# Full post-LN transformer layer in one hand-synchronised kernel: causal attention, layernorm, dense-evaluated top-1 MoE and second layernorm, one batch row per core

A Trainium2 kernel in raw Bass for eight cores, reviewed for correctness before it was run.

## The reference

~~~python
import numpy as np
import jax
import jax.numpy as jnp
def _softmax(x, axis=-1):
    return jax.nn.softmax(x, axis=axis)
def _gelu(x):
    return jax.nn.gelu(x, approximate=True)
def _silu(x):
    return jax.nn.silu(x)
def _sigmoid(x):
    return jax.nn.sigmoid(x)
def _layernorm(x, axis=-1, eps=1e-5):
    m = jnp.mean(x, axis=axis, keepdims=True)
    v = jnp.var(x, axis=axis, keepdims=True)
    return (x - m) / jnp.sqrt(v + eps)
def _scatter_add(tgt, idx, src, axis=0):
    return tgt.at[idx].add(src)
def _segment_sum(src, seg, n):
    return jax.ops.segment_sum(src, seg, n)
kernel_name = 'mk_seq_postln_d1_jaxref_1024_d004fa'
def setup_inputs(seed: int = 0):
    np.random.seed(seed)
    _w = jnp.asarray
    def _L0_attn_setup():
        import jax, jax.numpy as jnp
        import numpy as np
        B, S, D, H, A = (2, 2048, 1024, 16, 64)
        INIT_STD = 0.02
        key = jax.random.key(seed)
        ks = jax.random.split(key, 5)
        return {'residual': jax.random.normal(ks[0], (B, S, D), dtype=jnp.float32), 'Wq': jax.random.normal(ks[1], (H, D, A), dtype=jnp.float32) * INIT_STD, 'Wk': jax.random.normal(ks[2], (H, D, A), dtype=jnp.float32) * INIT_STD, 'Wv': jax.random.normal(ks[3], (H, D, A), dtype=jnp.float32) * INIT_STD, 'Wo': jax.random.normal(ks[4], (H, A, D), dtype=jnp.float32) * INIT_STD, 'bq': jnp.zeros((H, A), dtype=jnp.float32), 'bk': jnp.zeros((H, A), dtype=jnp.float32), 'bv': jnp.zeros((H, A), dtype=jnp.float32), 'bo': jnp.zeros((D,), dtype=jnp.float32)}
    _L0_attn_in = _L0_attn_setup()
    def _L0_ffn_setup():
        import jax, jax.numpy as jnp
        import numpy as np
        B, S, H, F, E = (2, 2048, 1024, 4096, 8)
        key = jax.random.key(seed)
        ks = jax.random.split(key, 4)
        x = jax.random.normal(ks[0], (B, S, H), dtype=jnp.float32)
        w_router = jax.random.normal(ks[1], (H, E), dtype=jnp.float32) * 0.02
        w1 = jax.random.normal(ks[2], (E, H, F), dtype=jnp.float32) * 0.02
        b1 = jnp.zeros((E, F), dtype=jnp.float32)
        w2 = jax.random.normal(ks[3], (E, F, H), dtype=jnp.float32) * 0.02
        b2 = jnp.zeros((E, H), dtype=jnp.float32)
        return {'x': x, 'w_router': w_router, 'w1': w1, 'b1': b1, 'w2': w2, 'b2': b2}
    _L0_ffn_in = _L0_ffn_setup()
    _d = {
        "L0_attn_residual": _L0_attn_in["residual"],
        "L0_attn_Wq": _L0_attn_in["Wq"],
        "L0_attn_Wk": _L0_attn_in["Wk"],
        "L0_attn_Wv": _L0_attn_in["Wv"],
        "L0_attn_Wo": _L0_attn_in["Wo"],
        "L0_attn_bq": _L0_attn_in["bq"],
        "L0_attn_bk": _L0_attn_in["bk"],
        "L0_attn_bv": _L0_attn_in["bv"],
        "L0_attn_bo": _L0_attn_in["bo"],
        "L0_ffn_w_router": _L0_ffn_in["w_router"],
        "L0_ffn_w1": _L0_ffn_in["w1"],
        "L0_ffn_b1": _L0_ffn_in["b1"],
        "L0_ffn_w2": _L0_ffn_in["w2"],
        "L0_ffn_b2": _L0_ffn_in["b2"],
    }
    _x0 = _d["L0_attn_residual"]
    _d["L0_attn_residual"] = jax.random.normal(jax.random.fold_in(jax.random.key(seed), 1), (8, 2048, 1024), dtype=_x0.dtype)
    del _x0
    return _d
def reference(L0_attn_residual, L0_attn_Wq, L0_attn_Wk, L0_attn_Wv, L0_attn_Wo, L0_attn_bq, L0_attn_bk, L0_attn_bv, L0_attn_bo, L0_ffn_w_router, L0_ffn_w1, L0_ffn_b1, L0_ffn_w2, L0_ffn_b2):
    def _L0_attn_ref(residual, Wq, Wk, Wv, Wo, bq, bk, bv, bo):
        import jax, jax.numpy as jnp
        import numpy as np
        B, S, D, H, A = (2, 2048, 1024, 16, 64)
        INIT_STD = 0.02
        q = jnp.einsum('bsd,hda->bhsa', residual, Wq) + bq[None, :, None, :]
        k = jnp.einsum('bsd,hda->bhsa', residual, Wk) + bk[None, :, None, :]
        v = jnp.einsum('bsd,hda->bhsa', residual, Wv) + bv[None, :, None, :]
        scale = 1.0 / jnp.sqrt(jnp.float32(q.shape[-1]))
        scores = jnp.einsum('bhsa,bhta->bhst', q, k) * scale
        s = scores.shape[-1]
        causal = jnp.tril(jnp.ones((s, s), dtype=bool))
        masked = jnp.where(causal, scores, jnp.float32(-100000.0))
        pattern = jax.nn.softmax(masked, axis=-1)
        z = jnp.einsum('bhst,bhta->bshа'.replace('а', 'a'), pattern, v)
        out = jnp.einsum('bsha,had->bsd', z, Wo) + bo
        return out
    def _L0_ffn_ref(x, w_router, w1, b1, w2, b2):
        import jax, jax.numpy as jnp
        import numpy as np
        B, S, H, F, E = (2, 2048, 1024, 4096, 8)
        Bs, Ss, Hs = x.shape
        n_experts = w1.shape[0]
        logits = jnp.einsum('bsh,he->bse', x, w_router)
        probs = jax.nn.softmax(logits, axis=-1)
        sel = jnp.argmax(probs, axis=-1)
        wgt = jnp.take_along_axis(probs, sel[..., None], axis=-1)[..., 0]
        xt = x.reshape(-1, Hs)
        sel_t = sel.reshape(-1)
        wgt_t = wgt.reshape(-1)
        out = jnp.zeros_like(xt)
        for e in range(n_experts):
            h = jax.nn.relu(xt @ w1[e] + b1[e])
            y = h @ w2[e] + b2[e]
            m = (sel_t == e).astype(xt.dtype) * wgt_t
            out = out + m[:, None] * y
        return out.reshape(Bs, Ss, Hs)
    x = L0_attn_residual
    x = _layernorm(x + _L0_attn_ref(x, L0_attn_Wq, L0_attn_Wk, L0_attn_Wv, L0_attn_Wo, L0_attn_bq, L0_attn_bk, L0_attn_bv, L0_attn_bo), axis=-1)
    x = _layernorm(x + _L0_ffn_ref(x, L0_ffn_w_router, L0_ffn_w1, L0_ffn_b1, L0_ffn_w2, L0_ffn_b2), axis=-1)
    return x
~~~

## The kernel

A first version; none has passed the check yet.

Each of eight cores computes one 2048-token sequence through attention, residual layernorm, an eight-expert top-1 MoE and a second layernorm. Matmul operands are bf16 with fp32 PSUM accumulation; residuals, softmax statistics and layernorm stay in fp32. One byte arena is carved into views reused from phase to phase, and within a block cross-engine dependencies, and same-engine ones off PE, carry an explicit semaphore. While attention runs, the GpSimd and sync queues convert the expert weights to bf16 in DRAM, so the FFN streams half the bytes.

~~~python
import numpy as np
from contextlib import ExitStack
import concourse.bass as bass
import concourse.mybir as mybir
from concourse.bass_utils import run_bass_kernel_spmd
F32 = mybir.dt.float32
BF16 = mybir.dt.bfloat16
AF = mybir.ActivationFunctionType
ALU = mybir.AluOpType
AX = mybir.AxisListType
S, Dm, NH, HA, FF, EX = 2048, 1024, 16, 64, 4096, 8
NDC, NHC, NTC, NFC, NTT, NG = 8, 8, 16, 32, 4, 4
AR_BYTES = 204288
def build_nc():
    nc = bass.Bass("TRN2", target_bir_lowering=False)
    x_h = nc.dram_tensor("x", [S, Dm], F32, kind="ExternalInput")
    wq_h = nc.dram_tensor("wq", [NH, Dm, HA], F32, kind="ExternalInput")
    wk_h = nc.dram_tensor("wk", [NH, Dm, HA], F32, kind="ExternalInput")
    wv_h = nc.dram_tensor("wv", [NH, Dm, HA], F32, kind="ExternalInput")
    wo_h = nc.dram_tensor("wo", [NH, HA, Dm], F32, kind="ExternalInput")
    bq_h = nc.dram_tensor("bq", [NH, HA], F32, kind="ExternalInput")
    bk_h = nc.dram_tensor("bk", [NH, HA], F32, kind="ExternalInput")
    bv_h = nc.dram_tensor("bv", [NH, HA], F32, kind="ExternalInput")
    bo_h = nc.dram_tensor("bo", [1, Dm], F32, kind="ExternalInput")
    wr_h = nc.dram_tensor("wr", [Dm, EX], F32, kind="ExternalInput")
    w1_h = nc.dram_tensor("w1", [EX, Dm, FF], F32, kind="ExternalInput")
    b1_h = nc.dram_tensor("b1", [EX, FF], F32, kind="ExternalInput")
    w2_h = nc.dram_tensor("w2", [EX, FF, Dm], F32, kind="ExternalInput")
    b2_h = nc.dram_tensor("b2", [EX, Dm], F32, kind="ExternalInput")
    out_h = nc.dram_tensor("out", [S, Dm], F32, kind="ExternalOutput")
    w1b_h = nc.dram_tensor("w1b", [EX, Dm, FF], BF16, kind="Internal")
    w2b_h = nc.dram_tensor("w2b", [EX, FF, Dm], BF16, kind="Internal")
    ctx = ExitStack()
    ar = ctx.enter_context(nc.sbuf_tensor("arena", [128, AR_BYTES], mybir.dt.uint8))
    def V(off, dtype, *dims):
        n = int(np.prod(dims)) * mybir.dt.size(dtype)
        assert off % 64 == 0 and off + n <= AR_BYTES, (off, n)
        ap = ar[:, off:off + n].bitcast(dtype)
        if len(dims) > 1:
            names = " ".join(f"d{i}" for i in range(len(dims)))
            kw = {f"d{i}": dims[i] for i in range(len(dims) - 1)}
            ap = ap.rearrange(f"p ({names}) -> p {names}", **kw)
        return ap
    O_IDB, O_IDF, O_MADD = 0, 256, 768
    O_BQS, O_BKS, O_B1S, O_WRB = 1280, 1344, 1408, 2432
    O_PROBS, O_M, O_SM = 2560, 2624, 2752
    O_STX, O_STW, O_STW2 = 4800, 12992, 21184
    O_STXB, O_S1 = 29376, 33472
    D0 = 41664
    O_QT, O_KT, O_VT = D0, D0 + 32768, D0 + 65536
    O_XT0, O_WSL = D0 + 98304, D0 + 131072
    O_PT, O_ZT = D0 + 98304, D0 + 114688
    O_WO, O_X1 = D0 + 98304, D0
    O_XT1, O_HT, O_ACC, O_W1B = D0 + 65536, D0 + 73728, D0 + 106496, D0 + 122880
    identb = V(O_IDB, BF16, 128)
    identf = V(O_IDF, F32, 128)
    madd = V(O_MADD, F32, 128)
    bq_s = V(O_BQS, F32, 8)
    bk_s = V(O_BKS, F32, 8)
    b1s = V(O_B1S, F32, EX, 32)
    wr_bf = V(O_WRB, BF16, 8, 8)
    probs = V(O_PROBS, F32, 8)
    Mw = V(O_M, F32, 4, 8)
    def SM(i):
        return V(O_SM + 64 * i, F32, 1)
    smax, ssum, srr, pmax = SM(0), SM(1), SM(2), SM(3)
    lsum, lsq, lmean, lvar = SM(4), SM(5), SM(6), SM(7)
    lrstd, lnmb, epsb, lm2, llog = SM(8), SM(9), SM(10), SM(11), SM(12)
    xstage = V(O_STX, F32, 2, 1024)
    wstage = V(O_STW, F32, 4, 1024)
    xbstage = V(O_STXB, BF16, 2, 1024)
    s1buf = V(O_S1, F32, 2, 1024)
    QT = V(O_QT, BF16, 8, 2048)
    KT = V(O_KT, BF16, 8, 2048)
    Vtm = V(O_VT, BF16, 16, 1024)
    XT0 = V(O_XT0, BF16, 8, 2048)
    Wslot = V(O_WSL, BF16, 8, 1024)
    PTg = V(O_PT, BF16, 16, 512)
    ZT = V(O_ZT, BF16, 8, 2048)
    P_bf = V(O_STX, BF16, 2048)
    P_sb = V(O_STW2, F32, 2048)
    Wo_bf = V(O_WO, BF16, 8, 1024)
    x1 = V(O_X1, F32, 16, 1024)
    XT1 = V(O_XT1, BF16, 8, 512)
    HT = V(O_HT, BF16, 32, 512)
    acc = V(O_ACC, F32, 4, 1024)
    W1R = V(O_W1B, BF16, 4, 8, 512)
    W2bf = V(O_STXB, BF16, 2, 1024)
    W2bf2 = V(D0 + 155648, BF16, 2, 1024)
    w2slot = [W2bf[:, 0, :], W2bf[:, 1, :], W2bf2[:, 0, :], W2bf2[:, 1, :]]
    cv_buf = [V(O_STW, BF16, 2048), V(O_STW + 4096, BF16, 2048),
              V(O_S1, BF16, 2048), V(O_S1 + 4096, BF16, 2048)]
    ones_row = ctx.enter_context(nc.sbuf_tensor("ones_row", [1, 128], BF16))
    bv_row = ctx.enter_context(nc.sbuf_tensor("bv_row", [1, Dm], BF16))
    bo_row = ctx.enter_context(nc.sbuf_tensor("bo_row", [1, Dm], BF16))
    b2s = ctx.enter_context(nc.sbuf_tensor("b2s", [EX, Dm], BF16))
    MT_bf = ctx.enter_context(nc.sbuf_tensor("MT_bf", [EX, 512], BF16))
    bstage = ctx.enter_context(nc.sbuf_tensor("bstage", [32, 128], F32))
    def sem(name):
        return nc.alloc_semaphore(name=name)
    w1b_p = w1b_h.ap().rearrange("e (dc p) f -> e p dc f", p=128)
    x_t = x_h.ap().rearrange("(n p) d -> n p d", p=128)
    out_t = out_h.ap().rearrange("(n p) d -> n p d", p=128)
    wq_p = wq_h.ap().rearrange("h d a -> d h a")
    wk_p = wk_h.ap().rearrange("h d a -> d h a")
    wv_p = wv_h.ap().rearrange("h d a -> d h a")
    wo_p = wo_h.ap().rearrange("h a d -> (h a) d")
    wr_p = wr_h.ap().rearrange("(c p) e -> p c e", p=128)
    bq_p = bq_h.ap().rearrange("(g y) a -> g (y a)", g=8)
    bk_p = bk_h.ap().rearrange("(g y) a -> g (y a)", g=8)
    bv_p = bv_h.ap().rearrange("h a -> (h a)").unsqueeze(0)
    b1_p = b1_h.ap().rearrange("e (p c) -> e p c", p=32)
    s_const, s_rows = sem("const_done"), sem("bias_rows_loaded")
    s_xld = [sem("x_loaded0"), sem("x_loaded1")]
    s_xcast, s_xtr, s_xev = sem("x_cast"), sem("x_transposed"), sem("xT_evacuated")
    s_bld, s_btr, s_bev = sem("b_loaded"), sem("b_transposed"), sem("b_evacuated")
    s_wrld, s_wrc = sem("wr_loaded"), sem("wr_cast")
    ps0 = ExitStack()
    ps_x = [ps0.enter_context(nc.psum_tensor(f"ps_x{i}", [128, 512], BF16)) for i in range(2)]
    ps_bias = ps0.enter_context(nc.psum_tensor("ps_bias", [128, 32], F32))
    bias_src = [(bq_p, 8), (bk_p, 8)] + [(b1_p[e], 32) for e in range(EX)]
    bias_dst = [(bq_s, 0.125), (bk_s, 1.0)] + [(b1s[:, e, :], 1.0) for e in range(EX)]
    with nc.Block() as blk:
        @blk.gpsimd
        def _(g):
            g.memset(identb[:, :], 0.0)
            g.memset(identf[:, :], 0.0)
            g.memset(madd[:, :], 0.0)
            g.memset(ones_row[:, :], 1.0)
            g.memset(epsb[:, :], 1e-5).then_inc(s_const, 1)
            g.wait_ge(s_const, 1)
            g.affine_select(identb[:, :], identb[:, :], [[-1, 128]], ALU.not_equal,
                            1.0, base=0, channel_multiplier=1)
            g.affine_select(identf[:, :], identf[:, :], [[-1, 128]], ALU.not_equal,
                            1.0, base=0, channel_multiplier=1)
            g.affine_select(madd[:, :], madd[:, :], [[-1, 128]], ALU.is_ge, -100000.0,
                            base=0, channel_multiplier=1).then_inc(s_const, 1)
            g.dma_start(bv_row[:, :], bv_p).then_inc(s_rows, 16)
            g.dma_start(bo_row[:, :], bo_h[0:1, :]).then_inc(s_rows, 16)
            g.dma_start(b2s[:, :], b2_h[:, :]).then_inc(s_rows, 16)
            g.wait_ge(s_rows, 48)
        @blk.sync
        def _(s):
            for tc in range(NTC):
                if tc >= 2:
                    s.wait_ge(s_xcast, tc - 1)
                s.dma_start(xstage[:, tc % 2, :], x_t[tc]).then_inc(s_xld[tc % 2], 16)
            s.dma_start(wstage[:, 0, 0:64].rearrange("p (c e) -> p c e", c=8),
                        wr_p).then_inc(s_wrld, 16)
            for j, (src, rows) in enumerate(bias_src):
                if j > 0:
                    s.wait_ge(s_btr, j)
                s.dma_start(bstage[0:rows, :], src).then_inc(s_bld, 16)
        @blk.vector
        def _(v):
            for tc in range(NTC):
                v.wait_ge(s_xld[tc % 2], 16 * (tc // 2 + 1))
                if tc >= 2:
                    v.wait_ge(s_xtr, 2 * (tc - 1))
                v.tensor_copy(xbstage[:, tc % 2, :], xstage[:, tc % 2, :]).then_inc(s_xcast, 1)
            v.wait_ge(s_wrld, 16)
            v.tensor_copy(wr_bf[:, :, :].rearrange("p c e -> p (c e)"),
                          wstage[:, 0, 0:64]).then_inc(s_wrc, 1)
            v.wait_ge(s_wrc, 1)
        @blk.tensor
        def _(t):
            t.wait_ge(s_const, 2)
            for tc in range(NTC):
                t.wait_ge(s_xcast, tc + 1)
                for pk in range(2):
                    if tc > 0:
                        t.wait_ge(s_xev, 2 * (tc - 1) + pk + 1)
                    for j in range(4):
                        dc = pk * 4 + j
                        ii = t.transpose(ps_x[pk][:, j * 128:(j + 1) * 128],
                                         xbstage[:, tc % 2, dc * 128:(dc + 1) * 128],
                                         identb[:, :])
                    ii.then_inc(s_xtr, 1)
            for j, (_, rows) in enumerate(bias_src):
                t.wait_ge(s_bld, 16 * (j + 1))
                if j > 0:
                    t.wait_ge(s_bev, j)
                t.transpose(ps_bias[:, 0:rows], bstage[0:rows, :],
                            identf[0:rows, 0:rows]).then_inc(s_btr, 1)
        @blk.scalar
        def _(a):
            for tc in range(NTC):
                for pk in range(2):
                    a.wait_ge(s_xtr, 2 * tc + pk + 1)
                    a.copy(XT0[:, pk * 4:(pk + 1) * 4, tc * 128:(tc + 1) * 128],
                           ps_x[pk][:, :].rearrange("p (a b) -> p a b", a=4)).then_inc(s_xev, 1)
            for j, (dst, scale) in enumerate(bias_dst):
                a.wait_ge(s_btr, j + 1)
                a.activation(dst, ps_bias[:, 0:bias_src[j][1]], AF.Identity, bias=0.0,
                             scale=scale).then_inc(s_bev, 1)
            a.wait_ge(s_bev, len(bias_dst))
    ps0.close()
    s_wld = [sem(f"w_loaded{i}") for i in range(4)]
    s_wcast, s_qkmm, s_qkev = sem("w_cast"), sem("qk_mm"), sem("qk_evacuated")
    s_vmm, s_vev = sem("v_mm"), sem("v_evacuated")
    ps1 = ExitStack()
    ps_qk = ps1.enter_context(nc.psum_tensor("ps_qk", [128, 4, 512], F32))
    ps_v = ps1.enter_context(nc.psum_tensor("ps_v", [128, 1024], F32))
    with nc.Block() as blk:
        @blk.sync
        def _(s):
            for wi, src in enumerate((wq_p, wk_p, wv_p)):
                for dc in range(NDC):
                    n = wi * 8 + dc
                    if n >= 4:
                        s.wait_ge(s_wcast, n - 3)
                    s.dma_start(wstage[:, dc % 4, :].rearrange("p (h a) -> p h a", h=16),
                                src[dc * 128:(dc + 1) * 128]).then_inc(s_wld[dc % 4], 16)
        @blk.vector
        def _(v):
            for wi in range(3):
                if wi > 0:
                    v.wait_ge(s_qkmm, 32 * wi)
                for dc in range(NDC):
                    n = wi * 8 + dc
                    v.wait_ge(s_wld[dc % 4], 16 * (n // 4 + 1))
                    v.tensor_copy(Wslot[:, dc, :], wstage[:, dc % 4, :]).then_inc(s_wcast, 1)
            for tc in range(NTC):
                v.wait_ge(s_vmm, tc + 1)
                v.tensor_copy(Vtm[:, tc, :], ps_v[:, :]).then_inc(s_vev, 1)
            v.wait_ge(s_vev, NTC)
        @blk.tensor
        def _(t):
            for wi in range(2):
                t.wait_ge(s_wcast, 8 * (wi + 1))
                for c in range(NHC):
                    for st in range(4):
                        n = wi * 32 + c * 4 + st
                        if n >= 4:
                            t.wait_ge(s_qkev, n - 3)
                        for dc in range(NDC):
                            ii = t.matmul(ps_qk[:, st, :], Wslot[:, dc, c * 128:(c + 1) * 128],
                                          XT0[:, dc, st * 512:(st + 1) * 512],
                                          start=(dc == 0), stop=(dc == NDC - 1))
                        ii.then_inc(s_qkmm, 1)
            t.wait_ge(s_wcast, 24)
            for tc in range(NTC):
                if tc > 0:
                    t.wait_ge(s_vev, tc)
                for half in range(2):
                    sl = ps_v[:, half * 512:(half + 1) * 512]
                    for dc in range(NDC):
                        t.matmul(sl, XT0[:, dc, tc * 128:(tc + 1) * 128],
                                 Wslot[:, dc, half * 512:(half + 1) * 512],
                                 start=(dc == 0), stop=False)
                    ii = t.matmul(sl, ones_row[:, :], bv_row[:, half * 512:(half + 1) * 512],
                                  start=False, stop=True)
                ii.then_inc(s_vmm, 1)
        @blk.scalar
        def _(a):
            for wi, (dst, scale, bias) in enumerate(((QT, 0.125, bq_s), (KT, 1.0, bk_s))):
                for c in range(NHC):
                    for st in range(4):
                        a.wait_ge(s_qkmm, wi * 32 + c * 4 + st + 1)
                        a.activation(dst[:, c, st * 512:(st + 1) * 512], ps_qk[:, st, :],
                                     AF.Identity, bias=bias[:, c:c + 1],
                                     scale=scale).then_inc(s_qkev, 1)
            a.wait_ge(s_qkev, 64)
    ps1.close()
    s_sc, s_tr, s_av = sem("scores_mm"), sem("p_transposed"), sem("av_mm")
    s_diag, s_max, s_rec, s_nrm = (sem("diag_masked"), sem("row_max"), sem("row_recip"),
                                   sem("p_normed"))
    s_full, s_exp, s_tev, s_zev = (sem("scores_copied"), sem("p_exp"), sem("pT_evacuated"),
                                   sem("zT_evacuated"))
    s_ptz = sem("pT_zeroed")
    s_cvi = [sem(f"cv_in{i}") for i in range(4)]
    s_cvo = [sem(f"cv_out{i}") for i in range(4)]
    ps2 = ExitStack()
    ps_sc = ps2.enter_context(nc.psum_tensor("ps_sc", [128, 2048], F32))
    ps_t = [ps2.enter_context(nc.psum_tensor(f"ps_t{i}", [128, 512], BF16)) for i in range(2)]
    ps_zt = ps2.enter_context(nc.psum_tensor("ps_zt", [128, 512], F32))
    cv_jobs = []
    for e in range(EX):
        for dc in range(NDC):
            for fh in range(2):
                cv_jobs.append((w1_h[e, dc * 128:(dc + 1) * 128, fh * 2048:(fh + 1) * 2048],
                                w1b_h[e, dc * 128:(dc + 1) * 128, fh * 2048:(fh + 1) * 2048]))
        for rc in range(FF // 128):
            cv_jobs.append((w2_h[e, rc * 128:(rc + 1) * 128, :],
                            w2b_h[e, rc * 128:(rc + 1) * 128, :]))
    NCV = len(cv_jobs)
    rows = [(g, h, q) for g in range(NG) for h in range(NH) for q in range(4)]
    def n_full(u):
        return u + 1 - min(16, u // 4 + 1)
    def n_packs(u):
        g, r = divmod(u, 64)
        return sum(64 * (k + 1) for k in range(g)) + r * (g + 1)
    with nc.Block() as blk:
        @blk.gpsimd
        def _(gp):
            for g in range(NG):
                for slot in range(4):
                    for tb in range(4 * g + slot + 1, 4 * g + 4):
                        ii = gp.memset(PTg[:, tb, slot * 128:(slot + 1) * 128], 0.0)
                ii.then_inc(s_ptz, 1)
            for i, (src, _) in enumerate(cv_jobs):
                if i >= 4:
                    gp.wait_ge(s_cvo[i % 4], 16 * (i // 4))
                gp.dma_start(cv_buf[i % 4][:, 0:src.shape[-1]], src).then_inc(s_cvi[i % 4], 16)
        @blk.sync
        def _(s):
            for i, (src, dst) in enumerate(cv_jobs):
                s.wait_ge(s_cvi[i % 4], 16 * (i // 4 + 1))
                s.dma_start(dst, cv_buf[i % 4][:, 0:src.shape[-1]]).then_inc(s_cvo[i % 4], 16)
            for i in range(4):
                s.wait_ge(s_cvo[i], 16 * (NCV // 4))
        @blk.tensor
        def _(t):
            last_pack = [-1, -1]
            def transposes(u):
                g, h, q = rows[u]
                t.wait_ge(s_nrm, u + 1)
                for pi in range(g + 1):
                    tb0 = 4 * pi
                    cnt = min(4, 4 * g + q + 1 - tb0)
                    ps = ps_t[pi % 2]
                    if last_pack[pi % 2] >= 0:
                        t.wait_ge(s_tev, last_pack[pi % 2] + 1)
                    for j in range(cnt):
                        ii = t.transpose(ps[:, j * 128:(j + 1) * 128],
                                         P_bf[:, (tb0 + j) * 128:(tb0 + j + 1) * 128],
                                         identb[:, :])
                    ii.then_inc(s_tr, 1)
                    last_pack[pi % 2] = n_packs(u) + pi
            def av(gh):
                g, h = divmod(gh, NH)
                p0 = (h % 2) * 64
                t.wait_ge(s_tev, n_packs(4 * gh + 4) if gh < 63 else n_packs(255) + 4)
                t.wait_ge(s_ptz, g + 1)
                if gh > 0:
                    t.wait_ge(s_zev, gh)
                for tb in range(4 * g + 4):
                    ii = t.matmul(ps_zt[p0:p0 + 64, :], Vtm[:, tb, h * 64:(h + 1) * 64],
                                  PTg[:, tb, :], start=(tb == 0), stop=(tb == 4 * g + 3),
                                  tile_position=((0, p0) if p0 else None))
                ii.then_inc(s_av, 1)
            for u, (g, h, q) in enumerate(rows):
                c, p0, tu = h // 2, (h % 2) * 64, (4 * g + q + 1) * 128
                if u > 0:
                    t.wait_ge(s_diag, u)
                    if n_full(u - 1) > 0:
                        t.wait_ge(s_full, n_full(u - 1))
                for lo in range(0, tu, 512):
                    hi = min(tu, lo + 512)
                    ii = t.matmul(ps_sc[:, lo:hi],
                                  QT[p0:p0 + 64, c, (4 * g + q) * 128:(4 * g + q + 1) * 128],
                                  KT[p0:p0 + 64, c, lo:hi], start=True, stop=True,
                                  tile_position=((p0, 0) if p0 else None))
                ii.then_inc(s_sc, 1)
                if q == 0:
                    if u > 0:
                        av(u // 4 - 1)
                else:
                    transposes(u - 1)
                if q == 3:
                    transposes(u)
            av(63)
        @blk.vector
        def _(v):
            for u, (g, h, q) in enumerate(rows):
                sf = (4 * g + q) * 128
                tu = sf + 128
                v.wait_ge(s_sc, u + 1)
                v.tensor_add(P_sb[:, sf:tu], ps_sc[:, sf:tu], madd[:, :]).then_inc(s_diag, 1)
                v.wait_ge(s_diag, u + 1)
                if sf > 0:
                    v.wait_ge(s_full, n_full(u))
                v.reduce_max(smax[:, :], P_sb[:, 0:tu], AX.X, negate=True).then_inc(s_max, 1)
                v.wait_ge(s_exp, u + 1)
                v.reciprocal(srr[:, :], ssum[:, :]).then_inc(s_rec, 1)
                v.wait_ge(s_rec, u + 1)
                v.tensor_scalar_mul(P_bf[:, 0:tu], P_bf[:, 0:tu],
                                    srr[:, 0:1]).then_inc(s_nrm, 1)
        @blk.scalar
        def _(a):
            def evacuate(u):
                g, h, q = rows[u]
                for pi in range(g + 1):
                    tb0 = 4 * pi
                    cnt = min(4, 4 * g + q + 1 - tb0)
                    a.wait_ge(s_tr, n_packs(u) + pi + 1)
                    a.copy(PTg[:, tb0:tb0 + cnt, q * 128:(q + 1) * 128],
                           ps_t[pi % 2][:, 0:cnt * 128].rearrange(
                               "p (a b) -> p a b", a=cnt)).then_inc(s_tev, 1)
            def z_out(gh):
                g, h = divmod(gh, NH)
                p0 = (h % 2) * 64
                a.wait_ge(s_av, gh + 1)
                a.copy(ZT[p0:p0 + 64, h // 2, g * 512:(g + 1) * 512],
                       ps_zt[p0:p0 + 64, :]).then_inc(s_zev, 1)
            for u, (g, h, q) in enumerate(rows):
                sf = (4 * g + q) * 128
                tu = sf + 128
                if sf > 0:
                    a.wait_ge(s_sc, u + 1)
                    a.wait_ge(s_diag, u + 1)
                    a.copy(P_sb[:, 0:sf], ps_sc[:, 0:sf]).then_inc(s_full, 1)
                if q == 0:
                    if u > 0:
                        z_out(u // 4 - 1)
                else:
                    evacuate(u - 1)
                a.wait_ge(s_max, u + 1)
                if u > 0:
                    a.wait_ge(s_tr, n_packs(u))
                a.activation(P_bf[:, 0:tu], P_sb[:, 0:tu], AF.Exp, bias=smax[:, 0:1],
                             scale=1.0, accum_out=ssum[:, :]).then_inc(s_exp, 1)
                if q == 3:
                    evacuate(u)
            z_out(63)
            a.wait_ge(s_zev, 64)
    ps2.close()
    s_wold = [sem(f"wo_loaded{i}") for i in range(4)]
    s_woc, s_omm, s_s1 = sem("wo_cast"), sem("o_mm"), sem("residual_added")
    s_xrl = [sem("xr_loaded0"), sem("xr_loaded1")]
    s_st, s_rstd, s_nmb, s_ln = (sem("ln_stat_step"), sem("ln_rstd"), sem("ln_shift"),
                                 sem("ln_done"))
    s_log = sem("ln_log")
    ps3 = ExitStack()
    ps_o = ps3.enter_context(nc.psum_tensor("ps_o", [128, 2, 1024], F32))
    def ln_stats(v, par, k):
        v.wait_ge(s_s1, k + 1)
        v.reduce_sum(lsum[:, :], s1buf[:, par, :], AX.X).then_inc(s_st, 1)
        v.scalar_tensor_tensor(s1buf[:, 1 - par, :], s1buf[:, par, :], 1.0, s1buf[:, par, :],
                               ALU.mult, ALU.mult, accum_out=lsq[:, :]).then_inc(s_st, 1)
        v.wait_ge(s_st, 6 * k + 2)
        v.tensor_scalar_mul(lmean[:, :], lsum[:, :], 1.0 / Dm).then_inc(s_st, 1)
        v.tensor_scalar_mul(lvar[:, :], lsq[:, :], 1.0 / Dm).then_inc(s_st, 1)
        v.wait_ge(s_st, 6 * k + 4)
        v.tensor_mul(lm2[:, :], lmean[:, :], lmean[:, :]).then_inc(s_st, 1)
        v.wait_ge(s_st, 6 * k + 5)
        v.tensor_sub(lvar[:, :], lvar[:, :], lm2[:, :]).then_inc(s_st, 1)
        v.wait_ge(s_rstd, k + 1)
        v.scalar_tensor_tensor(lnmb[:, :], lmean[:, :], -1.0, lrstd[:, :], ALU.mult,
                               ALU.mult).then_inc(s_nmb, 1)
    def ln_apply(a, par, dst, k):
        a.wait_ge(s_st, 6 * k + 6)
        a.activation(llog[:, :], lvar[:, :], AF.Ln, bias=epsb[:, 0:1],
                     scale=1.0).then_inc(s_log, 1)
        a.wait_ge(s_log, k + 1)
        a.activation(lrstd[:, :], llog[:, :], AF.Exp, bias=0.0, scale=-0.5).then_inc(s_rstd, 1)
        a.wait_ge(s_nmb, k + 1)
        a.activation(dst, s1buf[:, par, :], AF.Identity, bias=lnmb[:, 0:1],
                     scale=lrstd[:, 0:1]).then_inc(s_ln, 1)
    with nc.Block() as blk:
        @blk.sync
        def _(s):
            for c in range(NHC):
                if c >= 4:
                    s.wait_ge(s_woc, c - 3)
                s.dma_start(wstage[:, c % 4, :],
                            wo_p[c * 128:(c + 1) * 128, :]).then_inc(s_wold[c % 4], 16)
            for tc in range(NTC):
                if tc >= 2:
                    s.wait_ge(s_s1, tc - 1)
                s.dma_start(xstage[:, tc % 2, :], x_t[tc]).then_inc(s_xrl[tc % 2], 16)
        @blk.vector
        def _(v):
            for c in range(NHC):
                v.wait_ge(s_wold[c % 4], 16 * (c // 4 + 1))
                v.tensor_copy(Wo_bf[:, c, :], wstage[:, c % 4, :]).then_inc(s_woc, 1)
            for tc in range(NTC):
                v.wait_ge(s_omm, tc + 1)
                v.wait_ge(s_xrl[tc % 2], 16 * (tc // 2 + 1))
                if tc >= 2:
                    v.wait_ge(s_ln, tc - 1)
                v.tensor_add(s1buf[:, tc % 2, :], ps_o[:, tc % 2, :],
                             xstage[:, tc % 2, :]).then_inc(s_s1, 1)
                if tc > 0:
                    v.wait_ge(s_ln, tc)
                ln_stats(v, tc % 2, tc)
        @blk.tensor
        def _(t):
            t.wait_ge(s_woc, NHC)
            for tc in range(NTC):
                if tc >= 2:
                    t.wait_ge(s_s1, tc - 1)
                for half in range(2):
                    sl = ps_o[:, tc % 2, half * 512:(half + 1) * 512]
                    for c in range(NHC):
                        t.matmul(sl, ZT[:, c, tc * 128:(tc + 1) * 128],
                                 Wo_bf[:, c, half * 512:(half + 1) * 512],
                                 start=(c == 0), stop=False)
                    ii = t.matmul(sl, ones_row[:, :], bo_row[:, half * 512:(half + 1) * 512],
                                  start=False, stop=True)
                ii.then_inc(s_omm, 1)
        @blk.scalar
        def _(a):
            for tc in range(NTC):
                ln_apply(a, tc % 2, x1[:, tc, :], tc)
            a.wait_ge(s_ln, NTC)
    ps3.close()
    s_w1f = [sem(f"w1_loaded{i}") for i in range(4)]
    s_w2r = [sem(f"w2_loaded{i}") for i in range(4)]
    s_c1, s_t1, s_e1 = sem("x1_cast"), sem("x1_transposed"), sem("x1T_evacuated")
    s_rmm, s_rmx, s_rex, s_rst = (sem("router_mm"), sem("router_max"), sem("router_exp"),
                                  sem("router_step"))
    s_mt, s_mev, s_b2, s_b2e = (sem("m_transposed"), sem("mT_evacuated"), sem("b2_mm"),
                                sem("acc_begun"))
    s_hmm, s_hev, s_ymm, s_yev = (sem("h_mm"), sem("h_evacuated"), sem("y_mm"),
                                  sem("y_added"))
    s_out = [sem(f"out_stored{i}") for i in range(4)]
    for tt in range(NTT):
        ps4a = ExitStack()
        ps_x1 = [ps4a.enter_context(nc.psum_tensor(f"ps_x1{i}_{tt}", [128, 512], BF16))
                 for i in range(2)]
        ps_r = ps4a.enter_context(nc.psum_tensor(f"ps_r{tt}", [128, 8], F32))
        ps_mt = ps4a.enter_context(nc.psum_tensor(f"ps_mt{tt}", [8, 128], F32))
        ps_b2 = ps4a.enter_context(nc.psum_tensor(f"ps_b2{tt}", [128, 1024], F32))
        with nc.Block() as blk:
            @blk.sync
            def _(s):
                for k in range(2):
                    s.dma_start(W1R[:, k, :, :],
                                w1b_p[0, :, :, k * 512:(k + 1) * 512]).then_inc(s_w1f[k], 16)
            @blk.vector
            def _(v):
                for q in range(4):
                    tc = tt * 4 + q
                    if q >= 2:
                        v.wait_ge(s_t1, 2 * (tc - 1))
                    v.tensor_copy(xbstage[:, q % 2, :], x1[:, tc, :]).then_inc(s_c1, 1)
                    v.wait_ge(s_rmm, tc + 1)
                    v.reduce_max(smax[:, :], ps_r[:, :], AX.X, negate=True).then_inc(s_rmx, 1)
                    v.wait_ge(s_rex, tc + 1)
                    v.reciprocal(srr[:, :], ssum[:, :]).then_inc(s_rst, 1)
                    v.wait_ge(s_rst, 4 * tc + 1)
                    v.tensor_scalar_mul(probs[:, :], probs[:, :],
                                        srr[:, 0:1]).then_inc(s_rst, 1)
                    v.wait_ge(s_rst, 4 * tc + 2)
                    v.reduce_max(pmax[:, :], probs[:, :], AX.X).then_inc(s_rst, 1)
                    v.wait_ge(s_rst, 4 * tc + 3)
                    v.scalar_tensor_tensor(Mw[:, q, :], probs[:, :], pmax[:, 0:1], probs[:, :],
                                           ALU.is_equal, ALU.mult).then_inc(s_rst, 1)
                    v.wait_ge(s_b2, tc + 1)
                    if tt > 0:
                        v.wait_ge(s_out[q], 16 * tt)
                    v.tensor_copy(acc[:, q, :], ps_b2[:, :]).then_inc(s_b2e, 1)
                v.wait_ge(s_b2e, tt * 4 + 4)
            @blk.tensor
            def _(t):
                for q in range(4):
                    tc = tt * 4 + q
                    t.wait_ge(s_c1, tc + 1)
                    for pk in range(2):
                        if tc > 0:
                            t.wait_ge(s_e1, 2 * (tc - 1) + pk + 1)
                        for j in range(4):
                            dc = pk * 4 + j
                            ii = t.transpose(ps_x1[pk][:, j * 128:(j + 1) * 128],
                                             xbstage[:, q % 2, dc * 128:(dc + 1) * 128],
                                             identb[:, :])
                        ii.then_inc(s_t1, 1)
                    t.wait_ge(s_e1, 2 * tc + 2)
                    if tc > 0:
                        t.wait_ge(s_rex, tc)
                    for dc in range(NDC):
                        ii = t.matmul(ps_r[:, :], XT1[:, dc, q * 128:(q + 1) * 128],
                                      wr_bf[:, dc, :], start=(dc == 0), stop=(dc == NDC - 1))
                    ii.then_inc(s_rmm, 1)
                    t.wait_ge(s_rst, 4 * tc + 4)
                    t.transpose(ps_mt[:, :], Mw[:, q, :], identf[:, :]).then_inc(s_mt, 1)
                    t.wait_ge(s_mev, tc + 1)
                    if tc > 0:
                        t.wait_ge(s_b2e, tc)
                    for half in range(2):
                        ii = t.matmul(ps_b2[:, half * 512:(half + 1) * 512],
                                      MT_bf[0:8, q * 128:(q + 1) * 128],
                                      b2s[0:8, half * 512:(half + 1) * 512],
                                      start=True, stop=True)
                    ii.then_inc(s_b2, 1)
            @blk.scalar
            def _(a):
                for q in range(4):
                    tc = tt * 4 + q
                    for pk in range(2):
                        a.wait_ge(s_t1, 2 * tc + pk + 1)
                        a.copy(XT1[:, pk * 4:(pk + 1) * 4, q * 128:(q + 1) * 128],
                               ps_x1[pk][:, :].rearrange("p (a b) -> p a b",
                                                         a=4)).then_inc(s_e1, 1)
                    a.wait_ge(s_rmx, tc + 1)
                    a.activation(probs[:, :], ps_r[:, :], AF.Exp, bias=smax[:, 0:1], scale=1.0,
                                 accum_out=ssum[:, :]).then_inc(s_rex, 1)
                    a.wait_ge(s_mt, tc + 1)
                    a.copy(MT_bf[0:8, q * 128:(q + 1) * 128], ps_mt[:, :]).then_inc(s_mev, 1)
                a.wait_ge(s_mev, tt * 4 + 4)
        ps4a.close()
        ps4b = ExitStack()
        ps_all = ps4b.enter_context(nc.psum_tensor(f"ps_all{tt}", [128, 4096], F32))
        H0, Y0 = tt * EX * NFC, tt * EX * NFC
        with nc.Block() as blk:
            @blk.sync
            def _(s):
                for k in range(2, EX * 8):
                    e, hh = divmod(k, 8)
                    if k >= 4:
                        s.wait_ge(s_hmm, H0 + 4 * (k - 3))
                    s.dma_start(W1R[:, k % 4, :, :],
                                w1b_p[e, :, :, hh * 512:(hh + 1) * 512]).then_inc(
                                    s_w1f[k % 4], 16)
                for q in range(4):
                    s.wait_ge(s_ln, NTC + tt * 4 + q + 1)
                    s.dma_start(out_t[tt * 4 + q], acc[:, q, :]).then_inc(s_out[q], 16)
                if tt == NTT - 1:
                    for q in range(4):
                        s.wait_ge(s_out[q], 16 * NTT)
            @blk.tensor
            def _(t):
                for e in range(EX):
                    for fc in range(NFC):
                        k = e * 8 + fc // 4
                        n = e * NFC + fc
                        bank = fc % 4
                        t.wait_ge(s_w1f[k % 4], 16 * (tt * 16 + k // 4 + 1))
                        if n >= 4:
                            t.wait_ge(s_hev, H0 + n - 3)
                        if fc < 4 and e > 0:
                            t.wait_ge(s_yev, tt * 32 + (e - 1) * 4 + (1 if fc < 2 else 2))
                        for dc in range(NDC):
                            ii = t.matmul(ps_all[:, bank * 512:(bank + 1) * 512],
                                          W1R[:, k % 4, dc, (fc % 4) * 128:(fc % 4 + 1) * 128],
                                          XT1[:, dc, :], start=(dc == 0), stop=(dc == NDC - 1))
                        ii.then_inc(s_hmm, 1)
                    for fc in range(NFC):
                        n = e * NFC + fc
                        t.wait_ge(s_w2r[fc % 4], 16 * (tt * 64 + n // 4 + 1))
                        if fc == 0:
                            t.wait_ge(s_hev, H0 + (e + 1) * NFC)
                            if e > 0:
                                t.wait_ge(s_yev, tt * 32 + e * 4)
                        for q in range(4):
                            for half in range(2):
                                ii = t.matmul(ps_all[:, q * 1024 + half * 512:
                                                     q * 1024 + (half + 1) * 512],
                                              HT[:, fc, q * 128:(q + 1) * 128],
                                              w2slot[fc % 4][:, half * 512:(half + 1) * 512],
                                              start=(fc == 0), stop=(fc == NFC - 1))
                        ii.then_inc(s_ymm, 1)
            @blk.scalar
            def _(a):
                def w2_load(n):
                    e, fc = divmod(n, NFC)
                    if n >= 4:
                        a.wait_ge(s_ymm, Y0 + n - 3)
                    a.dma_start(w2slot[fc % 4],
                                w2b_h[e, fc * 128:(fc + 1) * 128, :]).then_inc(s_w2r[fc % 4], 16)
                for n in range(3):
                    w2_load(n)
                for e in range(EX):
                    for fc in range(NFC):
                        a.wait_ge(s_hmm, H0 + e * NFC + fc + 1)
                        if fc == 0 and e > 0:
                            a.wait_ge(s_ymm, Y0 + e * NFC)
                        a.activation(HT[:, fc, :], ps_all[:, (fc % 4) * 512:(fc % 4 + 1) * 512],
                                     AF.Relu, bias=b1s[:, e, fc:fc + 1],
                                     scale=1.0).then_inc(s_hev, 1)
                    for fc in range(NFC):
                        if e * NFC + fc + 3 < EX * NFC:
                            w2_load(e * NFC + fc + 3)
                for q in range(4):
                    ln_apply(a, q % 2, acc[:, q, :], NTC + tt * 4 + q)
                a.wait_ge(s_ln, NTC + tt * 4 + 4)
            @blk.vector
            def _(v):
                for e in range(EX):
                    v.wait_ge(s_ymm, Y0 + (e + 1) * NFC)
                    for q in range(4):
                        if e > 0:
                            v.wait_ge(s_yev, tt * 32 + (e - 1) * 4 + q + 1)
                        v.scalar_tensor_tensor(acc[:, q, :], ps_all[:, q * 1024:(q + 1) * 1024],
                                               Mw[:, q, e:e + 1], acc[:, q, :], ALU.mult,
                                               ALU.add).then_inc(s_yev, 1)
                for q in range(4):
                    k = NTC + tt * 4 + q
                    v.wait_ge(s_yev, tt * 32 + 28 + q + 1)
                    v.wait_ge(s_ln, k)
                    v.tensor_add(s1buf[:, q % 2, :], acc[:, q, :],
                                 x1[:, tt * 4 + q, :]).then_inc(s_s1, 1)
                    ln_stats(v, q % 2, k)
        ps4b.close()
    ctx.close()
    return nc
_NC_CACHE = None
def kernel(**inputs):
    global _NC_CACHE
    order = ["L0_attn_residual", "L0_attn_Wq", "L0_attn_Wk", "L0_attn_Wv",
             "L0_attn_Wo", "L0_attn_bq", "L0_attn_bk", "L0_attn_bv",
             "L0_attn_bo", "L0_ffn_w_router", "L0_ffn_w1", "L0_ffn_b1",
             "L0_ffn_w2", "L0_ffn_b2"]
    a = {k: np.ascontiguousarray(np.asarray(inputs[k], dtype=np.float32))
         for k in order}
    if _NC_CACHE is None:
        _NC_CACHE = build_nc()
    nc = _NC_CACHE
    shared = {
        "wq": a["L0_attn_Wq"], "wk": a["L0_attn_Wk"], "wv": a["L0_attn_Wv"],
        "wo": a["L0_attn_Wo"], "bq": a["L0_attn_bq"], "bk": a["L0_attn_bk"],
        "bv": a["L0_attn_bv"], "bo": a["L0_attn_bo"].reshape(1, Dm),
        "wr": a["L0_ffn_w_router"], "w1": a["L0_ffn_w1"], "b1": a["L0_ffn_b1"],
        "w2": a["L0_ffn_w2"], "b2": a["L0_ffn_b2"],
    }
    x = a["L0_attn_residual"]
    in_maps = [dict(shared, x=np.ascontiguousarray(x[c])) for c in range(8)]
    res = run_bass_kernel_spmd(nc, in_maps, core_ids=list(range(8)))
    return np.stack([np.asarray(res.results[c]["out"]) for c in range(8)], axis=0)
~~~

## The check

The check is the build for the chip, then a run in the instruction-level simulator with its race detector on. The run must end, and the outputs must be finite and agree with the reference within bounds. The ways it can end:

A. it passes
B. a data race: two accesses to the same memory (SBUF, PSUM or DRAM) that nothing orders, a PSUM bank conflict among them
C. a semaphore race: a wait that different increments can meet, or an increment or clear that is not ordered with a wait and can change what the wait sees
D. deadlock or hang: instructions wait on each other for ever, whether the build finds the cycle, the simulator stops, or the run times out
E. NaN or inf turns up in an output or on the way
F. wrong values: finite, but they differ from the reference by more than the check allows
G. a read of memory that was never written or still holds another tile's data, or an access out of bounds
H. the build refuses the kernel: no space, an operand or instruction that the hardware rules do not allow, or a check of the builder such as low-precision accumulation
I. the chip stops the program with an error

## The review, before the run

**Space.** The highest view, `W2bf2`, ends at 41664+159744 = 201408, under `AR_BYTES`. The arena plus the six small tensors is 212224 bytes, against about 212,800 usable. It fits, with about 600 bytes spare.

**Arena overlaps.** `P_bf`, `P_sb` and the four `cv_buf` are disjoint. `x1` ends where `XT1` begins. `Wo_bf` ends where `ZT` begins. `W1R` overlaps `ZT`, and W2 slots 0 and 1 overlap `xbstage`, but only across block boundaries, after the last readers have been waited for.

**Phases 0 and 1.** Staging slots are refilled only after the cast (`s_xcast >= tc-1`, `s_wcast >= n-3`), with one DMA semaphore per slot. `Wslot` is overwritten after `s_qkmm >= 32*wi`. `ps_qk` banks rotate under `s_qkev >= n-3`. Safe.

**Scores.**
- `ps_sc` is rewritten only after `s_diag >= u` and `s_full >= n_full(u-1)`. `n_full` gives 0, 1, 3, 3, 48, 49 for u = 0, 1, 3, 4, 63, 64, which matches the rows with `sf > 0`.
- ACT and DVE read the same score bank, but `a.wait_ge(s_diag, u + 1)` puts the ACT copy after the DVE add.
- Exp waits for `s_tr >= n_packs(u)` before it overwrites `P_bf`. That wait also orders `srr` and `ssum` reuse through `s_nrm`.

**Transposes and AV.**
- `n_packs(64)` = 64 and the total is 640, equal to the evacuations. PE and ACT walk packs in the same order.
- A third pack in a row waits for evacuation of the first. ACT can perform it, because scores(u) is issued before transposes(u-1). No cycle.
- The zeroed `PTg` blocks of group g are untouched by earlier groups. Group g+1 overwrites them only after `s_ptz`, then `s_av`, then `z_out`.

**Weight conversion.** There are 384 jobs, 96 per slot. The final wait of 1536 on each `s_cvo` precedes any read of `w1b` or `w2b`.

**Layernorm.** Six `s_st` increments per k match waits 6k+2, 6k+4, 6k+5 and 6k+6. Squares go into `s1buf[1-par]`, and DVE first waits for the previous `s_ln`. `lrstd` as ACT's own scale is ordered through `s_rstd` and `s_nmb`.

**Router.** Four `s_rst` steps per token tile. `ps_r` is reused after `s_rex >= tc`, and `ps_b2` after `s_b2e >= tc`. `acc` is overwritten after `s_out[q] >= 16*tt`.

**Experts.**
- `ps_all` fills all eight banks. The next expert's h banks 0–1 wait for the first `s_yev` and banks 2–3 for the second; y waits for all `s_hev`.
- `HT` reuse waits for `s_ymm >= Y0+e*32`.
- Per token tile, each `s_w1f` gets 16 loads and each `s_w2r` gets 64, as the waits assume.
- Prefetch three ahead through four W2 slots cannot cycle.

**Initialisation and masks.** `P_bf` is read only up to `tu`. Every `PTg` block that AV reads is evacuated or zeroed. The mask and identities have the right sense.

**Doubts.**
1. `ps_t`, `ps_x` and `ps_x1` are 1 KiB each, and `ps_r` and `ps_mt` precede `ps_b2`. If the allocator did not give each PSUM tensor its own bank, PE and ACT would collide (the Trainium skill, "PSUM — Partial Sum Buffer": two engines in one bank and quadrant is an error) or `ps_b2` would straddle banks. With bank padding, the counts are 7 in attention and 6 in the router.
2. Optional arguments such as `negate=True`, `accum_out` on `scalar_tensor_tensor` and `tile_position` must be accepted as written.
3. The least trusted place is the router. `xbstage` and `wr_bf` are bf16, so logits of spread about 0.64 carry errors near 0.002. Roughly 0.2% of tokens may pick another expert, with errors near 0.25 on those tokens. That is about 1% relative error overall, fine for a norm bound but bad for a strict maximum bound.

Variance is positive, `epsb` is added, and masked scores give exp 0, so NaN is unlikely.

A 0.62, B 0.08, C 0.02, D 0.03, E 0.02, F 0.12, G 0.02, H 0.08, I 0.01

Forecast: A

## The result

The version passed the check. It also gave the right result on a Trainium2 chip.

## Why

Nothing here compares two versions. The reasons below are read from the code, and the pass agrees with them. Every variant named is not run.

**Shared score bank.** For `sf` = 384, the diagonal columns 384–511 and the prefix 0–383 lie in the same 2 KiB bank of `ps_sc`. DVE reads the diagonal with `v.tensor_add` and ACT reads the prefix with `a.copy(P_sb[:, 0:sf], ps_sc[:, 0:sf])`. The line `a.wait_ge(s_diag, u + 1)` puts the copy second. With only `a.wait_ge(s_sc, u + 1)`, both engines could read the bank at once. The same wait keeps the copy off `P_sb` until the previous exp is done, because DVE has passed its wait on `s_exp` before that add.

**One `P_bf` and one `PTg`.** Exp overwrites `P_bf` after `a.wait_ge(s_tr, n_packs(u))`. `n_packs(u)` counts every pack of all earlier rows, 640 in total. ACT has by then already waited for the same count in `evacuate(u - 1)`, so this line repeats a guard. If `n_packs` were one too small in both places, exp could overwrite probabilities still being transposed. `PTg` is refilled only after `z_out` has waited for `s_av`. Evacuations up to group g leave that group's zeroed blocks alone, because they write blocks up to `4 * g + q` only and the memsets touch the blocks above. The next group does overwrite them, after AV has waited for `s_ptz` and `z_out` for `s_av`.

**Squares in the other row buffer.** `ln_stats` writes squares to `s1buf[:, 1 - par, :]`, which holds the row that ACT normalised last. In the output-projection block the guard is `v.wait_ge(s_ln, tc)`, and in the FFN it is `v.wait_ge(s_ln, k)`. The older wait `s_ln >= tc - 1` covers only the buffer about to be filled. With that wait alone, the squares could replace a row before ACT had normalised it.

**Eight banks shared by h and y.** In the FFN, h uses banks 0–3 and y uses all eight. Banks 0–1 hold y for q = 0, and banks 2–3 hold y for q = 1. The threshold `(1 if fc < 2 else 2)` matches this layout. A constant 1 would let PE write banks 2–3 while DVE still reads them. Each of the eight y accumulation groups has its own bank, so no group's start clears another's written-bits.

**DMA counts.** Each ring slot has its own semaphore, and a slot is reloaded only after its consumer has finished: `H0 + 4 * (k - 3)` for W1 and `Y0 + n - 3` for W2. Hence two loads never fill one count between them. The counts `tt * 16 + k // 4 + 1` and `tt * 64 + n // 4 + 1`, which the waits multiply by 16, equal the loads issued to that slot up to the one awaited. The converted weights are read only after all four `s_cvo` have reached 1536.

**Arena reuse.** Views such as `x1` over `QT` and `KT`, or `W1R` over `ZT`, change owner only between blocks. Some engines end their blocks with waits on their last results, for example `a.wait_ge(s_ln, NTC)`. PE has no such wait; the engines that read its last results wait for them.

**Numerics.** Row maxima, sums, residuals and layernorm stay in fp32, and `epsb` enters before `AF.Ln`. The bf16 router did not break the check's bounds. How many tokens changed expert, and how much margin was left, is not shown.

**Not settled.** `setup_inputs` sets `bq`, `bk`, `bv`, `bo`, `b1` and `b2` to zero. A wrong bias layout would therefore give the same output. The transposed bias layout reads correctly (`b1s[p, e, fc]` receives `b1[e, fc * 128 + p]`), but no run exercised it with nonzero values. The PSUM placement of the 1 KiB tensors is not printed either; the pass shows only that no conflict was found.

## On a chip

A simulator pass leaves real timing open: the Trainium skill, "PSUM — Partial Sum Buffer", says that two engines accessing one bank and quadrant at the same time end in an error status, with mostly wrong data. Here the chip also gave the right result, so for these inputs that gap is closed as far as the reported run goes. Nonzero biases remain untried in either place, which rests on the code of `setup_inputs`.

## The review in hindsight

The forecast was right. The deciding step was the work with real numbers: `n_full` at the group boundary, the 640 packs, six `s_st` increments per row, and the 16 and 64 loads per slot, each set against its wait. The sentence "`a.wait_ge(s_diag, u + 1)` puts the ACT copy after the DVE add" closed the bank conflict between those two readers.

There are two real flaws. The review never noticed that every bias in `setup_inputs` is zero, so the bias paths could not fail by value in this check; the inputs printed above show this. The router estimate, "errors near 0.25 on those tokens", was given without a derivation, and the result neither confirms nor refutes it.

The doubt about PSUM placement was left as a condition on the allocator. The pass is consistent with separate banks, but no printed layout confirms it.

## What to carry to other kernels

In a kernel with hand-placed semaphores, write each wait threshold as a count of increments and test it at the boundaries: the first trip, the change of group and the change of outer tile. Check PSUM by bank, not by column range, since two engines that read disjoint columns of one bank in the same 32-partition quadrant still need an order. When a second buffer doubles as scratch, look for a wait on its last reader and not only on the buffer about to be filled. See which inputs are zero in the check, because those paths are not proven by a pass.
